# A change to a kernel

A Trainium2 kernel in Tile for eight cores. Each change is traced through the code before it is run; then its result is given, and at the end why.

## The inputs

From the reference program:

~~~python
kernel_name = 'mk_decoder_postln_d1_seqx_r8_d68129'
~~~

The reference program's inputs, by name, type and shape, before any split over the cores:

~~~text
x: bfloat16 [4, 256, 256]
ctx_1024: bfloat16 [4, 256, 128]
L0_attn_q_kernel: bfloat16 [256, 2048]
L0_attn_k_kernel: bfloat16 [256, 512]
L0_attn_v_kernel: bfloat16 [256, 512]
L0_attn_out_kernel: bfloat16 [2048, 256]
L0_xattn_Wq: bfloat16 [128, 128]
L0_xattn_bq: bfloat16 [128]
L0_xattn_Wk: bfloat16 [128, 128]
L0_xattn_bk: bfloat16 [128]
L0_ffn_shared_w1: bfloat16 [2, 256, 176]
L0_ffn_shared_b1: bfloat16 [2, 176]
L0_ffn_shared_w2: bfloat16 [2, 176, 256]
L0_ffn_shared_b2: bfloat16 [2, 256]
L0_ffn_routed_w1: bfloat16 [16, 256, 176]
L0_ffn_routed_b1: bfloat16 [16, 176]
L0_ffn_routed_w2: bfloat16 [16, 176, 256]
L0_ffn_routed_b2: bfloat16 [16, 256]
L0_ffn_centroids: bfloat16 [16, 256]
L0_ffn_bias: bfloat16 [16]
~~~

## The kernel

This version passes the check below.

~~~python
import ml_dtypes
import numpy as np
from concourse import bass, mybir
from concourse.libnrt import PhysicalAddress, get_dma_mask_from_physical, logical_to_physical_core_id
BF = mybir.dt.bfloat16
F32 = mybir.dt.float32
ACTF = mybir.ActivationFunctionType
ALU = mybir.AluOpType
AX = mybir.AxisListType
NEG = -1e30
SCALE = 1.0 / np.sqrt(128.0)
def input_shard_spec():
    batch = ("core_a", "core_b")
    return {
        "x": (batch, None, None),
        "ctx_1024": (batch, None, None),
        "L0_attn_q_kernel": (None, "hbm"),
        "L0_attn_k_kernel": (None, "hbm"),
        "L0_attn_v_kernel": (None, "hbm"),
        "L0_attn_out_kernel": ("hbm", None),
    }
def _tables():
    bf = ml_dtypes.bfloat16
    ts = 10000.0 ** (np.arange(0, 128, 2, dtype=np.float32) / np.float32(128))
    ang = np.arange(256, dtype=np.float32)[None, :] / ts[:, None]
    ang = np.concatenate([ang, ang], axis=0)
    sign = np.where(np.arange(128) < 64, -1.0, 1.0)[:, None]
    trig = np.concatenate([np.cos(ang), sign * np.sin(ang)], axis=1).astype(bf)
    return trig
XS, WK, TRIG, WQ0, CST, WV, WQ1, CTX, XW, WO, CEN = range(11)
ARRIVAL = [3400, 3950, 4550, 5300, 5650, 6050, 6800, 7150, 7600, 9500, 9600]
ROT = 8
CUT = 144
STEP = {(1, 6): 1}
PLAN = [
    ("tr1", "PE"),
    ("tr0", "PE"),
    ("xT1", "DVE"),
    ("xT0", "ACT"),
    ("warm", 1),
    ("k0", "PE"),
    ("xTo", "POOL"),
    ("q2", "PE"),
    ("kc0", "DVE"),
    ("q0", "PE"),
    ("ks0", "DVE"),
    ("raw2", "ACT"),
    ("kr0", "DVE"),
    ("k1", "PE"),
    ("raw0", "ACT"),
    ("qc2", "DVE"),
    ("km0", "PE"),
    ("qs2", "DVE"),
    ("q4", "PE"),
    ("qc0", "POOL"),
    ("krs0", "ACT"),
    ("kc1", "DVE"),
    ("u12s", "PE"),
    ("ks1", "DVE"),
    ("raw4", "ACT"),
    ("loads", "SP"),
    ("kr1", "DVE"),
    ("qs0", "POOL"),
    ("q6", "PE"),
    ("qc4", "DVE"),
    ("u12m", "DVE"),
    ("km1", "PE"),
    ("c", "PE"),
    ("raw6", "ACT"),
    ("qs4", "POOL"),
    ("cT", "DVE"),
    ("u10s", "PE"),
    ("u12ae", "ACT"),
    ("qs6", "DVE"),
    ("M", "PE"),
    ("u00s", "PE"),
    ("c_own", "POOL"),
    ("u10m", "DVE"),
    ("m_hi", "ACT"),
    ("qc6", "POOL"),
    ("mb", "ACT"),
    ("krs1", "ACT"),
    ("u12ar", "DVE"),
    ("m_lo", "DVE"),
    ("vm", "PE"),
    ("u10ae", "ACT"),
    ("u12an1", "DVE"),
    ("u00m", "DVE"),
    ("cen", "PE"),
    ("u12an0", "POOL"),
    ("u14s", "PE"),
    ("cenT", "ACT"),
    ("v", "DVE"),
    ("u00ae", "ACT"),
    ("u04s", "PE"),
    ("u10ar", "DVE"),
    ("u14m", "DVE"),
    ("u10an1", "POOL"),
    ("u12at", "PE"),
    ("u10an0", "DVE"),
    ("u04m", "DVE"),
    ("u14ae", "ACT"),
    ("t", "PE"),
    ("u16s", "PE"),
    ("u00ar", "DVE"),
    ("u12av", "DVE"),
    ("u00an1", "POOL"),
    ("t_hi", "ACT"),
    ("u00an2", "DVE"),
    ("u10at", "PE"),
    ("u14ar", "DVE"),
    ("u04ae", "ACT"),
    ("u00an3", "DVE"),
    ("u12ao", "PE"),
    ("u14an0", "POOL"),
    ("u14an1", "DVE"),
    ("t_lo", "DVE"),
    ("u10av", "DVE"),
    ("warm", 1),
    ("X", "PE"),
    ("u16m", "DVE"),
    ("u00an0", "POOL"),
    ("u10ao", "PE"),
    ("u12ac", "ACT"),
    ("u14at", "PE"),
    ("u04ar", "DVE"),
    ("u10ac", "ACT"),
    ("Xm", "DVE"),
    ("u00at", "PE"),
    ("u04an1", "POOL"),
    ("u16ae", "ACT"),
    ("u14av", "DVE"),
    ("u10ay", "PE"),
    ("u00av", "DVE"),
    ("Xe", "ACT"),
    ("u12ay", "PE"),
    ("u04an3", "POOL"),
    ("u14ao", "PE"),
    ("u16ar", "DVE"),
    ("u04an0", "DVE"),
    ("u16be", "ACT"),
    ("u04an2", "DVE"),
    ("u00ao", "PE"),
    ("u16an0", "POOL"),
    ("Xr", "DVE"),
    ("u04at", "PE"),
    ("u14ac", "ACT"),
    ("Xn", "DVE"),
    ("u16br", "DVE"),
    ("u00ac", "ACT"),
    ("Xt", "PE"),
    ("u04av", "DVE"),
    ("u14ay", "PE"),
    ("aT_own", "ACT"),
    ("u16bn1", "DVE"),
    ("u16at", "PE"),
    ("u04ao", "PE"),
    ("aT", "DVE"),
    ("Xsend", "POOL"),
    ("u16av", "ACT"),
    ("u16bt", "PE"),
    ("u00ay", "PE"),
    ("u04ac", "ACT"),
    ("u16bv", "DVE"),
    ("Xnet", "NET"),
    ("u16ao", "PE"),
    ("u16bo", "PE"),
    ("u04ay", "PE"),
    ("u16ac", "ACT"),
    ("u16bc", "ACT"),
    ("u16by", "PE"),
    ("u16ay", "PE"),
    ("wx", "PE"),
    ("send1", "ACT"),
    ("send0", "DVE"),
    ("yown1", "ACT"),
    ("yown0", "DVE"),
]
def dma(i):
    return ARRIVAL[i]
class Schedule:
    def __init__(self):
        self.ops = {}
    def op(self, name, cost, emit, deps=(), slot=None, free=None, ready=0):
        self.ops[name] = dict(name=name, cost=cost, emit=emit, deps=list(deps), slot=slot, free=free, ready=ready)
    def run(self, warm):
        for name, eng in PLAN:
            if name == "warm":
                warm(eng)
            else:
                self.ops[name]["emit"](eng)
def kernel(tc, ins, outs):
    nc = tc.nc
    out = outs[0]
    trig_d = nc.inline_tensor(_tables(), name="trig_tab")
    ET = mybir.EngineType
    PS = bass.MemoryType.PSUM
    with tc.tile_pool(name="w", bufs=1) as wp, tc.tile_pool(name="t", bufs=2) as tp, tc.tile_pool(
        name="ps_s", bufs=3, space=PS
    ) as pps, tc.tile_pool(name="ps_m", bufs=3, space=PS) as ppm, tc.tile_pool(
        name="ps_y", bufs=1, space=PS
    ) as ppy, tc.tile_pool(name="ps_d", bufs=1, space=PS) as ppd:
        def sb(shape, name, dtype=BF):
            return wp.tile(shape, dtype, name=name)
        def sbank(shape, dtype=F32):
            return pps.tile(shape, dtype, name="sbank")
        def mbank(shape, dtype=F32):
            return ppm.tile(shape, dtype, name="mbank")
        xs = sb([128, 2, 256], "xs")
        ident = sb([128, 128], "ident")
        cst = sb([128, 384], "cst")
        trig = sb([128, 512], "trig")
        wk = sb([128, 2, 256], "wk")
        wv = sb([128, 2, 256], "wv")
        wq = sb([128, 2, 1024], "wq")
        wo = sb([128, 8, 256], "wo")
        ctx = sb([128, 2, 128], "ctx")
        xwq = sb([128, 128], "xwq")
        xwk = sb([128, 128], "xwk")
        xbq = sb([128, 1], "xbq")
        cent = sb([16, 256], "cent")
        rbias = sb([128, 16], "rbias")
        w1 = sb([128, 2, 16, 176], "w1")
        w2 = sb([128, 22, 256], "w2")
        sw1 = sb([128, 2, 352], "sw1")
        sw2 = sb([128, 3, 256], "sw2")
        b1 = sb([128, 22], "b1")
        sb1 = sb([1, 352], "sb1")
        ones = sb([1, 128], "ones")
        b2s = sb([128, 256], "b2s")
        sT = sb([128, 3, 128], "sT")
        junk = sb([128, 512], "junk")
        every = [sb([128, 2, 256], "every%d" % i) for i in range(4)]
        theirs = sb([128, 256], "theirs")
        aT = sb([128, 2, 2, 128], "aT")
        perm = cst[:, 0:128]
        mask = cst[:, 128:384]
        def diagonal(dst, shift, value, compare=ALU.not_equal, sign=1):
            nc.gpsimd.affine_select(
                out=dst,
                in_=dst,
                compare_op=compare,
                fill=value,
                base=shift,
                pattern=[[-sign, dst.shape[1]]],
                channel_multiplier=sign,
            )
        nc.vector.memset(junk[:], 0.0)
        nc.vector.memset(ident[:], 0.0)
        nc.vector.memset(cst[:], 0.0)
        diagonal(ident[:], 0, 1.0)
        diagonal(cst[:, 0:64], -64, -1.0)
        diagonal(cst[:, 64:128], 0, -1.0)
        diagonal(cst[:, 128:256], 0, NEG, ALU.is_ge, -1)
        diagonal(cst[:, 256:384], 0, NEG, ALU.is_ge)
        for i in range(4):
            nc.vector.memset(every[i][:], 0.0)
        nc.gpsimd.memset(b2s[:], 0.0)
        nc.gpsimd.memset(sT[96:128, 2, :], 1.0)
        nc.gpsimd.memset(sw2[96:128, 2, :], 0.0)
        nc.gpsimd.memset(ones[:], 1.0)
        def bc(a, shape):
            return a.to_broadcast(shape)
        with tc.collective(
            replica_groups=[list(range(8))], shared_outs=[theirs[:]] + [t[:] for t in every] + [aT[:]], sems=6
        ) as cc, tc.manual_schedule():
            sem_pair, sem_a, *sem_gather = cc.sems
            def row2(t):
                return t.rearrange("(p k) f -> p k f", k=2)
            q_d = row2(ins["L0_attn_q_kernel"])
            nc.sync.dma_start(out=xs[:], in_=ins["x"][0].rearrange("(n p) c -> p n c", p=128))
            nc.scalar.preload_act_table_set("natural_log_exp_and_others")
            nc.scalar.dma_start(out=wk[:], in_=row2(ins["L0_attn_k_kernel"]))
            nc.scalar.dma_start(out=trig[:], in_=trig_d[:, :])
            nc.sync.dma_start(out=wq[:, :, 0:512], in_=q_d[:, :, 0:512])
            nc.sync.dma_start(out=wv[:], in_=row2(ins["L0_attn_v_kernel"]))
            nc.sync.dma_start(out=wq[:, :, 512:1024], in_=q_d[:, :, 512:1024])
            nc.sync.dma_start(out=ctx[:], in_=ins["ctx_1024"][0].rearrange("(n p) c -> p n c", p=128))
            nc.sync.dma_start(out=xwq[:], in_=ins["L0_xattn_Wq"][:, :])
            nc.sync.dma_start(out=xwk[:], in_=ins["L0_xattn_Wk"][:, :])
            nc.sync.dma_start(out=xbq[:], in_=ins["L0_xattn_bq"][:].rearrange("(p o) -> p o", o=1))
            nc.sync.dma_start(out=wo[:], in_=ins["L0_attn_out_kernel"].rearrange("(h p) f -> p h f", p=128))
            nc.sync.dma_start(out=cent[:], in_=ins["L0_ffn_centroids"][:, :])
            nc.sync.dma_start(
                out=rbias[:], in_=ins["L0_ffn_bias"][:].rearrange("(o e) -> o e", o=1).to_broadcast([128, 16])
            )
            nc.sync.dma_start(out=b1[:], in_=ins["L0_ffn_routed_b1"][:, :].flatten().rearrange("(p j) -> p j", j=22))
            nc.sync.dma_start(out=sb1[:], in_=ins["L0_ffn_shared_b1"][:, :].flatten().rearrange("(o f) -> o f", o=1))
            pid = nc.partition_id()
            half = pid % 2
            own_off = (pid % 2) * 128
            oth_off = 128 - (pid % 2) * 128
            eps = sb([128, 1], "eps", F32)
            nc.gpsimd.memset(eps[:], 1e-5)
            dps = ppd.tile([128, 512], F32, name="dps")
            def warm(n, cols=512):
                for _ in range(n):
                    nc.tensor.matmul(dps[:, 0:cols], junk[:, 0:128], junk[:, 0:cols], start=True, stop=True)
            xT = sb([128, 2, 256], "xT")
            xTo = sb([128, 2, 128], "xTo")
            kr = sb([128, 2, 256], "kr")
            krs = sb([128, 2, 256], "krs")
            k_c = sb([128, 2, 256], "k_c")
            k_s = sb([128, 2, 256], "k_s")
            qc = sb([128, 8, 256], "qc")
            qs = sb([128, 8, 256], "qs")
            v_sb = sb([128, 2, 256], "v_sb")
            oT = sb([128, 8, 256], "oT")
            cos_b = bc(trig[:, None, 0:256], [128, 2, 256])
            sin_b = bc(trig[:, None, 256:512], [128, 2, 256])
            cT = sb([128, 256], "cT")
            m_hi = sb([128, 128], "m_hi")
            m_lo = sb([128, 128], "m_lo")
            m_b = sb([128, 1], "m_b", F32)
            t_hi = sb([128, 128], "t_hi")
            t_lo = sb([128, 128], "t_lo")
            aT_own = sb([128, 2, 128], "aT_own")
            c_own = sb([128, 128], "c_own")
            cenT = sb([128, 2, 16], "cenT")
            y_ps = [None, None]
            sch = Schedule()
            op = sch.op
            T = {}
            E = {"PE": nc.tensor, "ACT": nc.scalar, "DVE": nc.vector, "POOL": nc.gpsimd, "SP": nc.sync}
            def alloc(key, kind, shape, dtype=F32):
                T[key] = (sbank if kind == "s" else mbank)(shape, dtype)
            def copy(eng, dst, src):
                if eng == "ACT":
                    nc.scalar.copy(dst, src)
                else:
                    E[eng].tensor_copy(dst, src)
            def psum_copy(n, bf=False):
                return {"ACT": 51 + 0.833 * n, "DVE": 65 + (0.52 if bf else 1.04) * n}
            def mm_cost(cols):
                return {"PE": 0.515 * cols}
            def tr_ops(k):
                def emit(e):
                    alloc("x%d" % k, "m", [128, 256], BF)
                    for n in range(2):
                        nc.tensor.transpose(T["x%d" % k][:, n * 128 : (n + 1) * 128], xs[:, n, k::2], ident[:])
                op("tr%d" % k, mm_cost(256), emit, slot="m", ready=dma(XS))
                op("xT%d" % k, psum_copy(256, True), lambda e: copy(e, xT[:, k, :], T["x%d" % k][:]), ["tr%d" % k], free="tr%d" % k)
            tr_ops(0)
            tr_ops(1)
            op(
                "xTo",
                {"POOL": 340},
                lambda e: nc.gpsimd.tensor_copy(xTo[:], xT[:, :, bass.ds(own_off, 128)]),
                ["xT0", "xT1"],
            )
            def k_ops(g, swapped=True):
                def emit_k(e):
                    alloc("k%d" % g, "m", [128, 2, 256])
                    t = T["k%d" % g]
                    for k in range(2):
                        nc.tensor.matmul(
                            t[:, 0, :], wk[:, k, g * 128 : (g + 1) * 128], xT[:, k, :], start=k == 0, stop=k == 1
                        )
                    for half in range(2):
                        for k in range(2):
                            c0 = g * 128 + (1 - half) * 64
                            nc.tensor.matmul(
                                t[half * 64 : half * 64 + 64, 1, :],
                                wk[:, k, c0 : c0 + 64],
                                xT[:, k, :],
                                start=k == 0,
                                stop=k == 1,
                                skip_group_check=True,
                            )
                def emit_krs(e):
                    alloc("krs%d" % g, "m", [128, 256])
                    nc.tensor.matmul(T["krs%d" % g][:], perm, kr[:, g, :], start=True, stop=True)
                op("k%d" % g, mm_cost(1024), emit_k, ["xT0", "xT1"], slot="m", ready=dma(WK))
                op(
                    "kc%d" % g,
                    {"DVE": 331},
                    lambda e: nc.vector.scalar_tensor_tensor(
                        k_c[:, g, :], T["k%d" % g][:, 0, :], SCALE, trig[:, 0:256], ALU.mult, ALU.mult
                    ),
                    ["k%d" % g],
                    ready=dma(TRIG),
                )
                op(
                    "ks%d" % g,
                    {"DVE": 331},
                    lambda e: nc.vector.scalar_tensor_tensor(
                        k_s[:, g, :], T["k%d" % g][:, 1, :], SCALE, trig[:, 256:512], ALU.mult, ALU.mult
                    ),
                    ["k%d" % g, "kc%d" % g],
                    free="k%d" % g,
                    ready=dma(TRIG),
                )
                op(
                    "kr%d" % g,
                    {"DVE": 202},
                    lambda e: nc.vector.tensor_add(kr[:, g, :], k_c[:, g, :], k_s[:, g, :]),
                    ["kc%d" % g, "ks%d" % g],
                )
                if not swapped:
                    return
                op("km%d" % g, mm_cost(256), emit_krs, ["kr%d" % g], slot="m", ready=dma(CST))
                op(
                    "krs%d" % g,
                    psum_copy(256),
                    lambda e: copy(e, krs[:, g, :], T["krs%d" % g][:]),
                    ["km%d" % g],
                    free="km%d" % g,
                )
            k_ops(0)
            k_ops(1, ROT > 4)
            def emit_v(e):
                alloc("v", "m", [128, 2, 256])
                for n in range(2):
                    for k in range(2):
                        nc.tensor.matmul(
                            T["v"][:, n, :], xT[:, k, n * 128 : (n + 1) * 128], wv[:, k, :], start=k == 0, stop=k == 1
                        )
            op("vm", mm_cost(1024), emit_v, ["xT0", "xT1"], slot="m", ready=dma(WV))
            op("v", psum_copy(512), lambda e: copy(e, v_sb[:], T["v"][:]), ["vm"], free="vm")
            def q_ops(h0):
                key = "q%d" % h0
                raw = sb([128, 2, 256], "raw%d" % h0)
                def emit(e):
                    alloc(key, "m", [128, 2, 256])
                    for i in range(2):
                        for k in range(2):
                            nc.tensor.matmul(
                                T[key][:, i, :],
                                wq[:, k, (h0 + i) * 128 : (h0 + i + 1) * 128],
                                xT[:, k, :],
                                start=k == 0,
                                stop=k == 1,
                            )
                op(key, mm_cost(1024), emit, ["xT0", "xT1"], slot="m", ready=dma(WQ0 if h0 < 4 else WQ1))
                op("raw%d" % h0, psum_copy(512), lambda e: copy(e, raw[:], T[key][:]), [key], free=key)
                src = raw
                if h0 >= ROT:
                    src = sb([128, 2, 256], "rot%d" % h0)
                    def emit_rot(e):
                        nc.sync.dma_start(out=src[0:64], in_=raw[64:128])
                        nc.sync.dma_start(out=src[64:128], in_=raw[0:64])
                    op("rot%d" % h0, {"SP": 900}, emit_rot, ["raw%d" % h0])
                for nm_, dst, tab, a in (("qc", qc, cos_b, raw), ("qs", qs, sin_b, src)):
                    op(
                        nm_ + str(h0),
                        {"DVE": 335, "POOL": 1107},
                        (lambda dst, tab, a: lambda e: E[e].tensor_mul(dst[:, h0 : h0 + 2, :], a[:], tab))(dst, tab, a),
                        ["raw%d" % h0 if a is raw else "rot%d" % h0],
                        ready=dma(TRIG),
                    )
                if h0 >= ROT:
                    op(
                        "qr%d" % h0,
                        {"DVE": 335, "POOL": 1107},
                        lambda e: E[e].tensor_add(qc[:, h0 : h0 + 2, :], qc[:, h0 : h0 + 2, :], qs[:, h0 : h0 + 2, :]),
                        ["qc%d" % h0, "qs%d" % h0],
                    )
            for h0 in (0, 2, 4, 6):
                q_ops(h0)
            def unit(blk, h0, step):
                nh, nk = (4, 128) if blk == 0 else (2, 256)
                nb, g = nk // 128, h0 // 4
                u = "u%d%d" % (blk, h0)
                ql = slice(blk * 128, blk * 128 + 128)
                p = sb([128, nh, nk], u + "p")
                pt = sb([128, nb, nh, 128], u + "pt")
                nm = sb([128, nh], u + "nm", F32)
                sm = sb([128, nh], u + "sm", F32)
                r = sb([128, nh], u + "r", F32)
                def scores(e):
                    alloc(u, "s", [128, nh, nk])
                    s = T[u]
                    m = mask[:, 256 - nk : 256]
                    nc.tensor.matmul(s[:], ident[:], bc(m[:, None, :], [128, nh, nk]), start=True, stop=False)
                    for i in range(nh):
                        nc.tensor.matmul(
                            s[:, i, :], qc[:, h0 + i, ql], kr[:, g, 0:nk], start=False, stop=h0 >= ROT and i == nh - 1
                        )
                    for i in range(nh if h0 < ROT else 0):
                        nc.tensor.matmul(
                            s[:, i, :], qs[:, h0 + i, ql], krs[:, g, 0:nk], start=False, stop=i == nh - 1
                        )
                def exp(hs):
                    def emit(e):
                        for i in hs:
                            nc.scalar.activation(
                                p[:, i, :], T[u][:, i, :], ACTF.Exp, bias=nm[:, i : i + 1], accum_out=sm[:, i : i + 1]
                            )
                    return emit
                def recip(hs):
                    return lambda e: nc.vector.reciprocal(r[:, hs[0] : hs[-1] + 1], sm[:, hs[0] : hs[-1] + 1])
                def norm(i):
                    return lambda e: E[e].tensor_scalar(p[:, i, :], p[:, i, :], r[:, i : i + 1], None, ALU.mult)
                def trans(hs, key):
                    def emit(e):
                        alloc(key + "t", "m", [128, nb, step, 128], BF)
                        for i in hs:
                            for n in range(nb):
                                nc.tensor.transpose(
                                    T[key + "t"][:, n, i - hs[0], :], p[:, i, n * 128 : (n + 1) * 128], ident[:]
                                )
                    return emit
                def evac(hs, key):
                    return lambda e: copy(e, pt[:, :, hs[0] : hs[-1] + 1, :], T[key + "t"][:])
                def pv(hs, key):
                    def emit(e):
                        alloc(key + "o", "m", [128, step, 128])
                        for n in range(nb):
                            nc.tensor.matmul(
                                T[key + "o"][:],
                                v_sb[:, n, g * 128 : (g + 1) * 128],
                                pt[:, n, hs[0] : hs[-1] + 1, :],
                                start=n == 0,
                                stop=n == nb - 1,
                            )
                    return emit
                def oevac(hs, key):
                    return lambda e: copy(e, oT[:, h0 + hs[0] : h0 + hs[-1] + 1, ql], T[key + "o"][:])
                def y_mm(hs):
                    def emit(e):
                        if y_ps[0] is None:
                            y_ps[0] = ppy.tile([128, 256], F32, name="y")
                            y_ps[1] = ppd.tile([128, 256], F32, name="dps")
                        for i in hs:
                            for k in range(2):
                                first, last = sch.y_left >= 31, sch.y_left <= 2
                                sch.y_left -= 1
                                nc.tensor.matmul(
                                    y_ps[k][:, ql],
                                    wo[:, h0 + i, k::2],
                                    oT[:, h0 + i, ql],
                                    start=first,
                                    stop=last,
                                    skip_group_check=True,
                                )
                    return emit
                if h0 < ROT:
                    need = ["kr%d" % g, "krs%d" % g] + [f + str(h) for h in range(h0, h0 + nh, 2) for f in ("qc", "qs")]
                else:
                    need = ["kr1"] + ["qr%d" % h for h in range(h0, h0 + nh, 2)]
                op(u + "s", mm_cost(1536 if h0 < ROT else 1024), scores, need, slot="s", ready=dma(CST))
                op(
                    u + "m",
                    {"DVE": 598},
                    lambda e: nc.vector.tensor_reduce(nm[:], T[u][:], AX.X, ALU.max, negate=True),
                    [u + "s"],
                )
                exp_cost = 451 if blk else 344
                norm_cost = {"DVE": 196, "POOL": 894} if blk else {"DVE": 163, "POOL": 574}
                for f in range(0, nh, step):
                    hs = range(f, f + step)
                    key = u + chr(97 + f)
                    op(key + "e", {"ACT": exp_cost * step}, exp(hs), [u + "m"], free=u + "s" if f + step == nh else None)
                    op(key + "r", {"DVE": 85}, recip(hs), [key + "e"])
                    for i in hs:
                        op(key + "n%d" % i, norm_cost, norm(i), [key + "r"])
                    op(key + "t", mm_cost(step * nk), trans(hs, key), [key + "n%d" % i for i in hs], slot="m")
                    op(key + "v", psum_copy(step * nk, True), evac(hs, key), [key + "t"], free=key + "t")
                    op(key + "o", mm_cost(step * nk), pv(hs, key), [key + "v", "v"], slot="m")
                    op(key + "c", psum_copy(step * 128), oevac(hs, key), [key + "o"], free=key + "o")
                    op(key + "y", mm_cost(step * 256), y_mm(hs), [key + "c"], ready=dma(WO))
                    ally.append(key + "y")
            sch.y_left = 32
            units = ((1, 0), (1, 2), (0, 0), (1, 4), (1, 6), (0, 4))
            ally = []
            for blk, h0 in units:
                unit(blk, h0, STEP.get((blk, h0), 2 if blk else 4))
            xp = sb([128, 256], "xp")
            xnm = sb([128, 1], "xnm", F32)
            xsm = sb([128, 1], "xsm", F32)
            xr = sb([128, 1], "xr", F32)
            def emit_c(e):
                alloc("c", "m", [128, 256], BF)
                for n in range(2):
                    nc.tensor.transpose(T["c"][:, n * 128 : (n + 1) * 128], ctx[:, n, :], ident[:])
            def emit_mm(e):
                alloc("M", "m", [128, 129])
                nc.tensor.matmul(T["M"][:, 0:128], xwq[:], xwk[:], start=True, stop=True)
                nc.tensor.matmul(T["M"][:, 128:129], xwk[:], xbq[:], start=True, stop=True)
            def emit_tt(e):
                alloc("t", "m", [128, 128])
                nc.tensor.matmul(T["t"][:], m_hi[:], c_own[:], start=True, stop=False)
                nc.tensor.matmul(T["t"][:], m_lo[:], c_own[:], start=False, stop=True)
            def emit_xs(e):
                alloc("X", "s", [128, 256])
                nc.tensor.matmul(T["X"][:], t_hi[:], cT[:], start=True, stop=False)
                nc.tensor.matmul(T["X"][:], t_lo[:], cT[:], start=False, stop=True)
            def emit_xe(e):
                nc.scalar.activation(xp[:], T["X"][:], ACTF.Exp, bias=xnm[:, 0:1], accum_out=xsm[:, 0:1])
            def emit_xt(e):
                alloc("A", "m", [128, 2, 128], BF)
                for k in range(2):
                    nc.tensor.transpose(T["A"][:, k, :], xp[:, k::2], ident[:])
            def emit_xsend(e):
                for arm in tc.SwitchCoreId([ET.Pool]):
                    r = arm.logical % 8
                    ph = logical_to_physical_core_id(arm.logical - r + (r ^ 1), arm.node_id_4, trn_type="TRN2")
                    pa = PhysicalAddress.from_phys(ph)
                    cc.remote_dma(
                        aT[:, r % 2].rearrange("p k q -> p (k q)"),
                        aT_own[:].rearrange("p k q -> p (k q)"),
                        remote_sem=sem_a,
                        pid=pa.pnc,
                        routing_id=pa.rid,
                        dma_engine_mask=get_dma_mask_from_physical(arm.pa.phys, ph),
                    )
                    cc.wait_inc(sem_a, bin(get_dma_mask_from_physical(ph, arm.pa.phys)).count("1"), acquire=[aT[:]])
            def emit_cen(e):
                alloc("cen", "m", [128, 2, 16], BF)
                for k in range(2):
                    nc.tensor.transpose(T["cen"][:, k, :], cent[:, k::2], ident[0:16, 0:16])
            op("c", mm_cost(256), emit_c, [], slot="m", ready=dma(CTX))
            op("cT", psum_copy(256, True), lambda e: copy(e, cT[:], T["c"][:]), ["c"], free="c")
            op("M", mm_cost(128), emit_mm, [], slot="m", ready=dma(XW))
            op("m_hi", psum_copy(128), lambda e: copy(e, m_hi[:], T["M"][:, 0:128]), ["M"])
            op("mb", psum_copy(1), lambda e: copy(e, m_b[:], T["M"][:, 128:129]), ["M"])
            op("m_lo", {"DVE": 202}, lambda e: nc.vector.tensor_sub(m_lo[:], T["M"][:, 0:128], m_hi[:]), ["m_hi", "mb"], free="M")
            op(
                "c_own",
                {"DVE": 135, "ACT": 158, "POOL": 250},
                lambda e: copy(e, c_own[:], cT[:].rearrange("p (q i) -> p i q", i=2)[:, bass.ds(half, 1), :].rearrange("p i q -> p (i q)")),
                ["cT"],
            )
            op("t", mm_cost(256), emit_tt, ["m_lo", "c_own"], slot="m", ready=dma(XW))
            op(
                "t_hi",
                {"ACT": 251},
                lambda e: nc.scalar.activation(t_hi[:], T["t"][:], ACTF.Identity, bias=m_b[:, 0:1]),
                ["t", "mb"],
            )
            op(
                "t_lo",
                {"DVE": 263},
                lambda e: nc.vector.scalar_tensor_tensor(
                    t_lo[:], T["t"][:], m_b[:, 0:1], t_hi[:], ALU.add, ALU.subtract
                ),
                ["t_hi"],
                free="t",
            )
            op("X", mm_cost(512), emit_xs, ["t_lo", "cT"], slot="s")
            op("Xm", {"DVE": 331}, lambda e: nc.vector.tensor_reduce(xnm[:], T["X"][:], AX.X, ALU.max, negate=True), ["X"])
            op("Xe", {"ACT": 451}, emit_xe, ["Xm"], free="X")
            op("Xr", {"DVE": 75}, lambda e: nc.vector.reciprocal(xr[:], xsm[:]), ["Xe"])
            op(
                "Xn",
                {"DVE": 196, "POOL": 894},
                lambda e: E[e].tensor_scalar(xp[:], xp[:], xr[:, 0:1], None, ALU.mult),
                ["Xr"],
            )
            op("Xt", mm_cost(256), emit_xt, ["Xn"], slot="m")
            op("aT_own", psum_copy(256, True), lambda e: copy(e, aT_own[:], T["A"][:]), ["Xt"], free="Xt")
            op("Xsend", {"POOL": 600}, emit_xsend, ["aT_own"])
            op("Xnet", {"NET": 1200}, lambda e: None, ["Xsend"])
            op(
                "aT",
                {"POOL": 340, "DVE": 135, "ACT": 264},
                lambda e: copy(e, aT[:, bass.ds(half, 1)].rearrange("p i k q -> p (i k) q"), aT_own[:]),
                ["aT_own"],
            )
            op("cen", mm_cost(100), emit_cen, [], slot="m", ready=dma(CEN))
            op("cenT", psum_copy(32, True), lambda e: copy(e, cenT[:], T["cen"][:]), ["cen"], free="cen")
            y_send = sb([128, 2, 128], "y_send")
            y_own = sb([128, 2, 128], "y_own")
            def w_mm(src, first=False, last=False):
                for k in range(2):
                    nc.tensor.matmul(
                        T["w"][:].rearrange("t (i q) -> t i q", i=2), src[:, k, :], aT[:, :, k, :], start=first and k == 0, stop=False, skip_group_check=True
                    )
                    nc.tensor.matmul(
                        T["w"][:, k * 128 : (k + 1) * 128],
                        src[:, k, :],
                        ident[:],
                        start=False,
                        stop=last and k == 1,
                        skip_group_check=True,
                    )
            def emit_wx(e):
                alloc("w", "s", [128, 256])
                w_mm(xTo[:], first=True)
            op("wx", mm_cost(768), emit_wx, ["aT", "Xnet", "xTo"], slot="s")
            sch.send = []
            def y_copy(dst, k, off):
                def emit(e):
                    src = y_ps[k][:, bass.ds(off, 128)]
                    i = nc.scalar.copy(dst[:, k, :], src) if e == "ACT" else nc.vector.tensor_copy(dst[:, k, :], src)
                    sch.send.append(i)
                return emit
            def emit_loads(e):
                for n in range(2):
                    nc.sync.dma_start(
                        out=sw1[:, :, n * 176 : (n + 1) * 176],
                        in_=ins["L0_ffn_shared_w1"][n].rearrange("(p k) f -> p k f", k=2),
                    )
                for k in range(2):
                    nc.sync.dma_start(
                        out=w1[:, k], in_=ins["L0_ffn_routed_w1"].rearrange("e (p k) f -> k p e f", k=2)[k]
                    )
                nc.sync.dma_start(out=b2s[0:128:8, :], in_=ins["L0_ffn_routed_b2"][:, :])
            op("loads", {"SP": 1600}, emit_loads, ["rot%d" % h for h in range(ROT, 8, 2)])
            for k, e in ((0, "DVE"), (1, "ACT")):
                op("send%d" % k, {e: psum_copy(128)[e]}, y_copy(y_send, k, oth_off), ally)
            for k, e in ((0, "DVE"), (1, "ACT")):
                op("yown%d" % k, {e: psum_copy(128)[e]}, y_copy(y_own, k, own_off), ["send%d" % k])
            warm(5)
            sch.run(warm)
            send = sch.send[0]
            for arm in tc.SwitchCoreId([ET.Pool]):
                r = arm.logical % 8
                ph = logical_to_physical_core_id(arm.logical - r + (r ^ 1), arm.node_id_4, trn_type="TRN2")
                pa = PhysicalAddress.from_phys(ph)
                cc.remote_dma(
                    theirs[:],
                    y_send[:].rearrange("p k t -> p (k t)"),
                    remote_sem=sem_pair,
                    pid=pa.pnc,
                    routing_id=pa.rid,
                    dma_engine_mask=get_dma_mask_from_physical(arm.pa.phys, ph),
                )
                cc.wait_inc(sem_pair, bin(get_dma_mask_from_physical(ph, arm.pa.phys)).count("1"), acquire=[theirs[:]])
            late = []
            sw2_d = ins["L0_ffn_shared_w2"].rearrange("n f d -> (n f) d")
            late.append(
                nc.sync.dma_start(out=sw2[:, 0:2, :], in_=sw2_d[0:256].rearrange("(j p) d -> p j d", p=128))
            )
            late.append(nc.sync.dma_start(out=sw2[0:96, 2, :], in_=sw2_d[256:352]))
            late.append(nc.sync.dma_start(out=sw2[96:98, 2, :], in_=ins["L0_ffn_shared_b2"][:, :]))
            w2_d = ins["L0_ffn_routed_w2"].rearrange("e f d -> (e f) d").rearrange("(p j) d -> p j d", j=22)
            late.append(nc.sync.dma_start(out=w2[:, 0:11], in_=w2_d[:, 0:11]))
            late.append(nc.sync.dma_start(out=w2[:, 11:22], in_=w2_d[:, 11:22]))
            tc.add_manual_dep(
                late[0].ins,
                send.ins.name,
                mybir.DependencyInfo(mybir.DependencyClass.Sync, mybir.DependencyReason.DATA),
                reason="exchange first",
            )
            z1 = ppd.tile([128, 256], F32, name="dps")
            th = theirs[:].rearrange("p (k t) -> p k t", k=2)
            def z_mm(src, first=False, last=False):
                for k in range(2):
                    nc.tensor.matmul(
                        z1[:, k * 128 : (k + 1) * 128],
                        src[:, k, :],
                        ident[:],
                        start=first and k == 0,
                        stop=last and k == 1,
                        skip_group_check=True,
                    )
            hT = sb([128, 22, 128], "hT")
            h_banks = {}
            def shared_bias(o, j, start):
                nc.tensor.matmul(
                    o, sb1[:, j * 128 : j * 128 + o.shape[0]], ones[:], start=start, stop=False, skip_group_check=True
                )
            def bias_mm(gi):
                t = sbank([128, 4, 128]) if gi in (0, 1, 5) else mbank([128, 4, 128])
                n = 4 if gi < 5 else 2
                nc.tensor.matmul(
                    t[:, 0:n, :],
                    ident[:],
                    bc(b1[:, gi * 4 : gi * 4 + n, None], [128, n, 128]),
                    start=True,
                    stop=False,
                    skip_group_check=True,
                )
                if gi == 5:
                    for j in range(2):
                        shared_bias(t[:, 2 + j, :], j, False)
                h_banks[gi] = t
            z_mm(xTo[:], first=True)
            z_mm(y_own[:])
            w_mm(y_own[:])
            bias_mm(0)
            z_mm(th, last=True)
            w_mm(th, last=True)
            for gi in (1, 2, 3, 4):
                bias_mm(gi)
            accs = ppd.tile([96, 128], F32, name="dps")
            shared_bias(accs[:], 2, True)
            bias_mm(5)
            lnv = sb([128, 2], "lnv", F32)
            def rsqrt(dst, var, bias):
                nc.scalar.activation(lnv[:, 0:1], var, ACTF.Ln, bias=bias[:, 0:1])
                nc.scalar.activation(dst[:], lnv[:, 0:1], ACTF.Exp, scale=-0.5)
            st1 = sb([128, 6], "st1", F32)
            mv1 = sb([128, 2], "mv1", F32)
            st2 = sb([128, 6], "st2", F32)
            mv2 = sb([128, 2], "mv2", F32)
            e2 = sb([128, 1], "e2", F32)
            rs2 = sb([128, 1], "rs2", F32)
            wc = sb([128, 256], "wc", F32)
            x2b = sb([128, 256], "x2b")
            x2 = sb([128, 256], "x2", F32)
            x2T = sb([128, 2, 128], "x2T")
            nc.vector.bn_stats(st1[:], z1[:])
            nc.vector.bn_aggr(mv1[:], st1[:])
            nc.vector.bn_stats(st2[:], T["w"][:])
            nc.vector.tensor_scalar(e2[:], mv1[:, 1:2], 1e-5, 1e-5, ALU.add, ALU.mult)
            nc.vector.bn_aggr(mv2[:], st2[:])
            rsqrt(rs2, mv2[:, 1:2], e2)
            nc.vector.tensor_scalar(wc[:], T["w"][:], mv2[:, 0:1], None, ALU.subtract)
            for k in range(2):
                ks = slice(k * 128, (k + 1) * 128)
                nc.vector.tensor_scalar(x2b[:, ks], wc[:, ks], rs2[:, 0:1], None, ALU.mult)
            nc.gpsimd.tensor_scalar(x2[:], wc[:], rs2[:, 0:1], None, ALU.mult)
            for k in range(2):
                x2T_ps = ppy.tile([128, 128], BF, name="y")
                nc.tensor.transpose(x2T_ps[:], x2b[:, k * 128 : (k + 1) * 128], ident[:])
                if k == 0:
                    nc.scalar.copy(x2T[:, k, :], x2T_ps[:])
                else:
                    nc.vector.tensor_copy(x2T[:, k, :], x2T_ps[:])
            w1v = w1[:].rearrange("p k e (q j) -> p k (e q) j", j=22)
            def hidden(gi, k):
                t = h_banks[gi]
                for i in range(4):
                    if gi == 5 and i >= 2:
                        w = sw1[:, k, (i - 2) * 128 : (i - 1) * 128]
                    else:
                        w = w1v[:, k, :, gi * 4 + i]
                    nc.tensor.matmul(
                        t[:, i, :], w, x2T[:, k, :], start=False, stop=k == 1 and i == 3, skip_group_check=True
                    )
            hidden(0, 0)
            hidden(1, 0)
            lg_ps = ppy.tile([128, 16], F32, name="y")
            for k in range(2):
                nc.tensor.matmul(lg_ps[:], x2T[:, k, :], cenT[:, k, :], start=k == 0, stop=k == 1)
            ex = sb([128, 16], "ex", F32)
            sg = sb([128, 16], "sg", F32)
            sc = sb([128, 16], "sc", F32)
            top = sb([128, 8], "top", F32)
            g0 = sb([128, 16], "g0", F32)
            gsum = sb([128, 1], "gsum", F32)
            gr = sb([128, 1], "gr", F32)
            gx = sb([128, 16, 8], "gx")
            gb = sb([128, 128], "gb")
            nc.scalar.activation(ex[:], lg_ps[:], ACTF.Exp, scale=-1.0)
            nc.vector.tensor_scalar(ex[:], ex[:], 1.0, None, ALU.add)
            nc.vector.reciprocal(sg[:], ex[:])
            nc.vector.tensor_add(sc[:], sg[:], rbias[:])
            nc.vector.max(top[:], sc[:])
            nc.vector.scalar_tensor_tensor(g0[:], sc[:], top[:, 3:4], sc[:], ALU.is_ge, ALU.mult, accum_out=gsum[:])
            nc.vector.tensor_scalar(gsum[:], gsum[:], 1e-8, None, ALU.max)
            nc.vector.reciprocal(gr[:], gsum[:])
            nc.vector.tensor_scalar(gx[:], bc(g0[:, :, None], [128, 16, 8]), gr[:, 0:1], None, ALU.mult)
            def relu(gi):
                n = 4 if gi < 5 else 2
                hr = sb([128, 4, 128], "hr%d" % gi)
                nc.scalar.activation(hr[:, 0:n], h_banks[gi][:, 0:n], ACTF.Relu)
                return hr
            def gate(gi, hr):
                n = 4 if gi < 5 else 2
                nc.vector.tensor_mul(hT[:, gi * 4 : gi * 4 + n, :], hr[:, 0:n], bc(gb[:, None, :], [128, n, 128]))
            hr = {}
            hidden(0, 1)
            hr[0] = relu(0)
            hidden(1, 1)
            hr[1] = relu(1)
            for k in range(2):
                nc.tensor.matmul(accs[:], sw1[:, k, 256:352], x2T[:, k, :], start=False, stop=k == 1, skip_group_check=True)
            nc.scalar.activation(sT[0:96, 2, :], accs[:], ACTF.Relu)
            for gi in (2, 5):
                hidden(gi, 0)
                hidden(gi, 1)
                hr[gi] = relu(gi)
            nc.scalar.activation(sT[:, 0:2, :], h_banks[5][:, 2:4, :], ACTF.Relu)
            hidden(3, 0)
            hidden(3, 1)
            gb_ps = ppd.tile([128, 128], F32, name="dps")
            nc.tensor.matmul(gb_ps[:], gx[:].rearrange("t e r -> t (e r)"), ident[:], start=True, stop=True)
            nc.vector.tensor_copy(gb[:], gb_ps[:])
            hr[3] = relu(3)
            hidden(4, 0)
            hidden(4, 1)
            hr[4] = relu(4)
            order = (0, 1, 2, 5, 3, 4)
            for gi in order:
                gate(gi, hr[gi])
            z3 = sb([128, 256], "z3")
            st3 = sb([128, 2, 6], "st3", F32)
            mv3 = sb([128, 2], "mv3", F32)
            rs3 = sb([128, 1], "rs3", F32)
            res = sb([128, 256], "res")
            x2n = x2[:].rearrange("p (k q) -> p q k", k=2)
            cols = [slice(0, CUT), slice(CUT, 256)]
            acc = [ppy.tile([128, CUT], F32, name="y"), sbank([128, 256 - CUT])]
            def down(gi, half, last=False):
                cs = cols[half]
                js = range(gi * 4, gi * 4 + (4 if gi < 5 else 2))
                for j in js:
                    nc.tensor.matmul(
                        acc[half][:],
                        hT[:, j, :],
                        w2[:, j, cs],
                        start=False,
                        stop=last and j == js[-1],
                        skip_group_check=True,
                    )
            for half in range(2):
                for c in range(3):
                    nc.tensor.matmul(
                        acc[half][:], sT[:, c, :], sw2[:, c, cols[half]], start=c == 0, stop=False, skip_group_check=True
                    )
            for half in range(2):
                nc.tensor.matmul(acc[half][:], gb[:], b2s[:, cols[half]], start=False, stop=False, skip_group_check=True)
            for gi in (0, 1, 2):
                for half in range(2):
                    down(gi, half)
            for half in range(2):
                for gi in (5, 3, 4):
                    down(gi, half, last=gi == 4)
                cs = cols[half]
                nc.vector.scalar_tensor_tensor(
                    z3[:, cs].rearrange("p (q k) -> p q k", k=2),
                    x2n[:, cs.start // 2 : cs.stop // 2, :],
                    2.0,
                    acc[half][:].rearrange("p (q k) -> p q k", k=2),
                    ALU.mult,
                    ALU.add,
                )
                nc.vector.bn_stats(st3[:, half, :], z3[:, cs])
            nc.vector.bn_aggr(mv3[:], st3[:])
            rsqrt(rs3, mv3[:, 1:2], eps)
            nc.vector.tensor_scalar(res[:], z3[:], mv3[:, 0:1], rs3[:, 0:1], ALU.subtract, ALU.mult)
            for arm in tc.SwitchCoreId([ET.Pool]):
                r = arm.logical % 8
                ph = logical_to_physical_core_id(arm.logical - r, arm.node_id_4, trn_type="TRN2")
                pa = PhysicalAddress.from_phys(ph)
                cc.remote_dma(
                    every[r // 2][:, r % 2, :],
                    res[:],
                    remote_sem=sem_gather[r // 2],
                    pid=pa.pnc,
                    routing_id=pa.rid,
                    dma_engine_mask=get_dma_mask_from_physical(arm.pa.phys, ph),
                )
                if r == 0:
                    for part in range(4):
                        peers = [
                            logical_to_physical_core_id(arm.logical + s, arm.node_id_4, trn_type="TRN2")
                            for s in range(part * 2, part * 2 + 2)
                        ]
                        cc.wait_inc(
                            sem_gather[part],
                            sum(bin(get_dma_mask_from_physical(p, arm.pa.phys)).count("1") for p in peers),
                            acquire=[every[part][:]],
                        )
        for part in range(4):
            (nc.sync, nc.scalar)[part % 2].dma_start(
                out=out[part].rearrange("(r p) f -> p r f", r=2),
                in_=every[part][:],
            )
~~~

## The check

Each version is built for the chip and then run in the instruction-level simulator with its race detector on. The run must end, and the outputs must be finite and agree with the reference within bounds. A version can fail by a data race, a semaphore race, a deadlock, NaN or inf, wrong values, a read of memory that it has not written, or a refusal by the build. The simulator fills memory that was never written with NaN and refuses most reads of bytes that still belong to an earlier tile. Tile gives a tile its slot at its first write; tiles of one tag take their slots in the order in which the code first writes them, while other ready work may be reordered; a deadlock over slots is found when the kernel is built.

## Change 1, to the kernel above

~~~diff
--- before.py
+++ after.py
@@ -28,7 +28,7 @@
     trig = np.concatenate([np.cos(ang), sign * np.sin(ang)], axis=1).astype(bf)
     return trig
 XS, WK, TRIG, WQ0, CST, WV, WQ1, CTX, XW, WO, CEN = range(11)
-ARRIVAL = [3400, 3950, 4550, 5300, 5650, 6050, 6800, 7150, 7600, 9500, 9600]
+ARRIVAL = [2960, 3500, 4700, 4300, 4150, 5100, 5900, 6250, 6600, 8250, 8300]
 ROT = 8
 CUT = 144
 STEP = {(1, 6): 1}
@@ -36,8 +36,10 @@
     ("tr1", "PE"),
     ("tr0", "PE"),
     ("xT1", "DVE"),
+    ("ws0", "DVE"),
+    ("ws1", "DVE"),
     ("xT0", "ACT"),
-    ("warm", 1),
+    ("k0a", "PE"),
     ("k0", "PE"),
     ("xTo", "POOL"),
     ("q2", "PE"),
@@ -349,28 +351,41 @@
                 ["xT0", "xT1"],
             )
             def k_ops(g, swapped=True):
+                wks = sb([128, 2, 2, 64], "wks%d" % g)
+                def emit_swap(e):
+                    w = wk[:, :, g * 128 : (g + 1) * 128].rearrange("p k (h c) -> p k h c", h=2)
+                    copy(e, wks[:], w[:, :, ::-1, :])
+                def weights(k, swapped):
+                    return wks[:, k].rearrange("p h c -> p (h c)") if swapped else wk[:, k, g * 128 : (g + 1) * 128]
                 def emit_k(e):
                     alloc("k%d" % g, "m", [128, 2, 256])
-                    t = T["k%d" % g]
-                    for k in range(2):
-                        nc.tensor.matmul(
-                            t[:, 0, :], wk[:, k, g * 128 : (g + 1) * 128], xT[:, k, :], start=k == 0, stop=k == 1
-                        )
-                    for half in range(2):
+                    for i in range(2):
                         for k in range(2):
-                            c0 = g * 128 + (1 - half) * 64
                             nc.tensor.matmul(
-                                t[half * 64 : half * 64 + 64, 1, :],
-                                wk[:, k, c0 : c0 + 64],
-                                xT[:, k, :],
-                                start=k == 0,
-                                stop=k == 1,
-                                skip_group_check=True,
+                                T["k%d" % g][:, i, :], weights(k, i == 1), xT[:, k, :], start=k == 0, stop=k == 1
                             )
                 def emit_krs(e):
                     alloc("krs%d" % g, "m", [128, 256])
                     nc.tensor.matmul(T["krs%d" % g][:], perm, kr[:, g, :], start=True, stop=True)
-                op("k%d" % g, mm_cost(1024), emit_k, ["xT0", "xT1"], slot="m", ready=dma(WK))
+                def emit_first(e):
+                    alloc("k%d" % g, "m", [128, 2, 256])
+                    emit_part(1)
+                def emit_part(k):
+                    for i in range(2):
+                        nc.tensor.matmul(
+                            T["k%d" % g][:, i, :],
+                            weights(k, i == 1),
+                            xT[:, k, :],
+                            start=k == 1 and i == 0,
+                            stop=k == 0,
+                            skip_group_check=True,
+                        )
+                op("ws%d" % g, {"DVE": 200, "ACT": 306, "POOL": 340}, emit_swap, ready=dma(WK))
+                if g == 0:
+                    op("k0a", mm_cost(512), emit_first, ["xT1", "ws0"], slot="m", ready=dma(WK))
+                    op("k0", mm_cost(512), lambda e: emit_part(0), ["k0a", "xT0"])
+                else:
+                    op("k%d" % g, mm_cost(1024), emit_k, ["xT0", "xT1", "ws%d" % g], slot="m", ready=dma(WK))
                 op(
                     "kc%d" % g,
                     {"DVE": 331},
@@ -387,7 +402,7 @@
                         k_s[:, g, :], T["k%d" % g][:, 1, :], SCALE, trig[:, 256:512], ALU.mult, ALU.mult
                     ),
                     ["k%d" % g, "kc%d" % g],
-                    free="k%d" % g,
+                    free="k0a" if g == 0 else "k%d" % g,
                     ready=dma(TRIG),
                 )
                 op(
~~~

### Trace

1. The hunks, in order.
 - `ARRIVAL` gets eleven new numbers.
 - `PLAN` gains `("ws0","DVE")` and `("ws1","DVE")` after `xT1`, and replaces `("warm", 1)` by `("k0a","PE")` before `k0`.
 - `k_ops` gains SBUF tiles `wks0` and `wks1`, bf16 [128,2,2,64], plus `emit_swap` and `weights`. `emit_k` is rewritten without the 64-partition outputs.
 - `emit_first` and `emit_part` split `k0` by contraction half in one "mbank" bank. The ops `ws%d` and `k0a` are registered.
 - `free=` for `ks0` becomes `"k0a"`.

2. `ARRIVAL`. `dma(i)` feeds only `ready=`, and `Schedule.run` calls only `warm(eng)` or `self.ops[name]["emit"](eng)`. The `ready`, `deps`, `cost`, `slot` and `free` fields are stored and never used to emit. The numbers therefore cannot change an instruction, and neither can the changed `free`.

3. `PLAN` names against registered ops. `ws0` and `ws1` are registered for g = 0 and 1, `k0a` and `k0` in the g == 0 branch, and `k1` in the else branch. `op("ws%d" % g, {...}, emit_swap, ready=...)` matches the signature `op(name, cost, emit, deps=(), ...)`. No lookup misses. `emit_first` calls `emit_part`, defined just below it, but the call happens in `sch.run`, much later. `g` is the argument of `k_ops`, so each closure keeps its own value. The inner parameter `swapped` of `weights` shadows the outer one only inside that helper; `if not swapped: return` still sees `ROT > 4`, which is True. The removed loop variable `half` was local to `emit_k`, so the outer `half = pid % 2` is untouched.

4. Who writes `wks` before its first read? `copy("DVE", wks[:], w[:, :, ::-1, :])` becomes `nc.vector.tensor_copy`. For g = 0 it is planned before `k0a`; for g = 1 before `k1`. The whole tile is written: 2·2·64 = 256 elements per partition, 512 bytes. Its source `wk` is filled by `nc.scalar.dma_start(out=wk[:], ...)`, issued earlier in program order, so the dependency tracker has a writer to make the copy wait on. The DMA waits on nothing that DVE does later, so no cycle arises. Growth is 1 KiB per partition in total, small.

5. Is the reversed operand legal for the engine? `w` has free steps k: 256, h: 64, c: 1. After `::-1` it starts 64 elements further on with h step −64 and counts 2, 2, 64. Partitions remain dim 0 alone, three free dimensions fit a 4-D pattern, and all addresses stay within the row. For g = 1, k = 1 the row range is 384..511 of 512. The Trainium skill's SBUF page reports VectorE reads with a later step of one row backwards behaving as a plain element step, so a negative step is encodable. The innermost step is +1 and source and destination are different tiles, so the two-port modes cannot overlap them. Whether the slicing syntax takes a negative stride is not shown by the kernel's other slices, which step forwards; the printed lines show no refusal.

6. Do the swapped weights have the right columns? The old code put columns `c0 = g*128 + (1-half)*64` into output partitions half·64... The new `wks[:, k, h, c]` holds `wk[:, k, g*128 + (1-h)*64 + c]`, flattened by "p h c -> p (h c)" to column h·64 + c. Output partition 0 takes column 64 and partition 64 takes column 0, as before. `[2,64]` inside one k is contiguous, so the rearrange is a plain 128-wide stationary operand. The sine table that `ks` multiplies is unaltered.

7. Does the split accumulation lose a partial sum? The tile [128,2,256] fp32 is 2048 bytes, exactly one bank.
 - `emit_part(1)`, i = 0: `start` is True, clearing the bits of the bank over four quadrants and overwriting columns 0..255.
 - `emit_part(1)`, i = 1: `start` False. Bits of columns 256..511 are clear, so it overwrites and sets them; stale data or NaN is not added.
 - `emit_part(0)`, i = 0 and i = 1: `start = k == 1 and i == 0` is False, bits set, both add.
 
 The Trainium skill's PSUM page gives this as the idiom: the start flag only on the first matmul in the bank, later groups in disjoint columns. A second start on i = 1 would have cleared i = 0's bits; the code does not issue one. Matmuls complete in program order, and between `k0a` and `k0` the plan has no PE entry, so no other write enters the bank. `skip_group_check=True` covers the two open groups.

8. `emit_k` for g = 1. Here i = 0 runs k = 0 with start, then k = 1 with stop. Then i = 1, k = 0 clears the bank's bits again, but i = 0 is complete and its data stays. i = 1, k = 1 then adds to set bits. Correct.

9. Does the earlier `k0a` read unwritten `xT`? It reads `xT[:, 1, :]`, written by `xT1` on DVE, the entry right before `ws0`. `xT[:, 0, :]` is written by ACT in `xT0`, planned before `k0a`, and of the two parts of `k0` only `emit_part(0)` reads it. Both writers precede their readers, so tracking gives the waits, even if it orders by whole tile.

10. Slots of "mbank", three buffers. First-write order: x1, x0, k0, then q2, q0, k1. `k0a` takes the third slot, allocated once in `emit_first`; `k0` reuses `T["k0"]`. q2 and q0 take the slots of x1 and x0, released by `xT1` and `xT0`; neither waits on later PE work. k1 needs a free slot, which k0's can be: its last readers `kc0` and `ks0` stand in `PLAN` before `k1`. On DVE the order is xT1, ws0, ws1, kc0, ks0, and the new copies wait only on a DMA. No cycle.

11. The removed `warm` wrote only the `dps` bank from `junk`. `warm(5)` and the later single warm remain, and nothing reads `dps` as data. Its `y_ps[1]` successor has the same tag and starts with its own `start`. Nothing waited on the dropped matmul.

12. Weighing. The contraction order k = 1 then k = 0 changes only fp32 rounding. The riskiest access is the no-start write to `T["k0"][:, 1, :]`, closed by `start=k == 1 and i == 0` one instruction earlier in the same bank. The remaining doubt is the builder's handling of `::-1`. The forecast is that the version passes.

Verdict before the run: it passes the check (chance of passing: 90 in 100).

### Result

The version passed the check.

## Why change 1 passed

A near version was refused by the build:

~~~text
AssertionError: matmul: the stationary operand (lhsT) lowers to [[512, 128], [-64, 2], [1, 64]], which must be a [K, M] pattern with exactly one free dimension (got 3 dims including the partition dim); slice or rearrange lhsT so its free dims merge (the compiler back end: "RHS AP can only have one free dimension")
~~~

From that version to this one:

~~~diff
--- before.py
+++ after.py
@@ -37,4 +37,6 @@
     ("tr0", "PE"),
     ("xT1", "DVE"),
+    ("ws0", "DVE"),
+    ("ws1", "DVE"),
     ("xT0", "ACT"),
     ("k0a", "PE"),
@@ -350,7 +352,10 @@
             )
             def k_ops(g, swapped=True):
+                wks = sb([128, 2, 2, 64], "wks%d" % g)
+                def emit_swap(e):
+                    w = wk[:, :, g * 128 : (g + 1) * 128].rearrange("p k (h c) -> p k h c", h=2)
+                    copy(e, wks[:], w[:, :, ::-1, :])
                 def weights(k, swapped):
-                    w = wk[:, k, g * 128 : (g + 1) * 128]
-                    return w.rearrange("p (h c) -> p h c", h=2)[:, ::-1, :] if swapped else w
+                    return wks[:, k].rearrange("p h c -> p (h c)") if swapped else wk[:, k, g * 128 : (g + 1) * 128]
                 def emit_k(e):
                     alloc("k%d" % g, "m", [128, 2, 256])
@@ -376,9 +381,10 @@
                             skip_group_check=True,
                         )
+                op("ws%d" % g, {"DVE": 200, "ACT": 306, "POOL": 340}, emit_swap, ready=dma(WK))
                 if g == 0:
-                    op("k0a", mm_cost(512), emit_first, ["xT1"], slot="m", ready=dma(WK))
+                    op("k0a", mm_cost(512), emit_first, ["xT1", "ws0"], slot="m", ready=dma(WK))
                     op("k0", mm_cost(512), lambda e: emit_part(0), ["k0a", "xT0"])
                 else:
-                    op("k%d" % g, mm_cost(1024), emit_k, ["xT0", "xT1"], slot="m", ready=dma(WK))
+                    op("k%d" % g, mm_cost(1024), emit_k, ["xT0", "xT1", "ws%d" % g], slot="m", ready=dma(WK))
                 op(
                     "kc%d" % g,
~~~

The easiest place to break was the half-swapped stationary operand. TensorE needs 128 weight columns with the two 64-column halves exchanged, and the builder accepts only one free dimension there. The near version passed `wk` reversed in place, `[:, ::-1, :]`, which lowered to `[[512, 128], [-64, 2], [1, 64]]`, and the build refused it; the rule comes from that message.

Here the reversal moves to a DVE copy, `copy(e, wks[:], w[:, :, ::-1, :])`, and the matmul reads `wks[:, k].rearrange("p h c -> p (h c)")`. With strides 64 and 1 and counts 2 and 64, the two dims merge into one run of 128. The pass shows that the build takes the negative step on the copy's source. `ws0` and `ws1` stand in `PLAN` before `k0a` and `k1`, so each `wks` has its writer before its reader.

The second risk is the split accumulation: both halves of the `k0` tile share one 2 KiB bank and both sums are open at once. `start=k == 1 and i == 0` clears the bank's bits once. The i = 1 matmul then overwrites where bits are clear, and `emit_part(0)` adds to both halves. That is the PSUM page's idiom of a start flag only on the first matmul, with groups in disjoint columns.

The trace in hindsight. The forecast was right. Steps 5, 6 and 7 decided it: the negative step sits on a VectorE read, the weights reach the matmul as "a plain 128-wide stationary operand", and one start flag serves the bank.

Recounted per partition: 2·2·64 = 256 elements, 512 bytes per tile and 1 KiB for both; the `k0` tile is 2·256·4 = 2048 bytes; for g = 1, k = 1 the columns are 384 to 511 of 512.

Step 5 left open whether the builder takes `::-1` on the copy; the pass settles that for the build and simulator, and a chip run is not run. Step 6 named the one-run operand without the builder's rule, which the near version's message supplies.

To carry over. When a plain matmul's weights are permuted by a view, work out the [step, count] list of the stationary operand: it must merge to one free dimension, and a reversed block order in one operand does not; a copy that lays it out first, as here, or one matmul per block, as before the change, gives operands that do.
